# A change to a kernel

A Trainium2 kernel in raw Bass. Each change is traced through the code before it is run; then its result is given, and at the end why.

## The kernel

This version passes the check below. Parts that the changes do not touch are left out, as marked.

~~~python
import concourse.bass as bass
from concourse import mybir
from contextlib import ExitStack
import numpy as np
F32 = mybir.dt.float32
F16 = mybir.dt.float16
ALU = mybir.AluOpType
ACT = mybir.ActivationFunctionType
AX = mybir.AxisListType
P = 128
NB, SEQ, D = 128, 64, 128
HID = 512
HEADS, HD = 16, 8
TILES = NB * SEQ // P
G = 4
NG = TILES // G
SPG = G * P // SEQ
CH = HID // P
SLOT = 32
VW = 2 * (2 * HD + 1)
AVN = 96
EPS = 1e-5
MAGIC = 1.5 * 2 ** 23
HALF_MAGIC = 1.5 * 2 ** 10
C_CREDIT = 1
HBANK = (1, 2, 6, 7)
BACK_LAG = {"B": 3, "D": 3}
LEAD = 2
CBUF = 4
def wait(eng, sem, count):
    if not (isinstance(count, int) and count <= 0):
        eng.wait_ge(sem, count)
def run_stages(eng, bodies, between, extra):
    names = list(bodies)
    if names[0] != "A":
        for i in sorted(extra):
            extra[i]()
    def one(s, i):
        bodies[s](i, i % CBUF)
        if s == "A" and i in extra:
            extra[i]()
    for k, s in enumerate(names):
        if k == 0:
            one(s, -2)
            one(s, -1)
        for i in range(LEAD):
            one(s, i)
        with eng.Fori(0, (NG - 2 * LEAD) // CBUF) as j:
            for u in range(LEAD, LEAD + CBUF):
                bodies[s](CBUF * j + u, u % CBUF)
        for i in range(NG - LEAD, NG):
            one(s, i)
        for i in range(LEAD):
            if k + 1 < len(names):
                bodies[names[k + 1]](i - LEAD, (i - LEAD) % CBUF)
            one(s, NG + i)
        if k + 1 < len(names):
            between(names[k + 1])
def there(i):
    return not isinstance(i, int) or 0 <= i < NG
def program(nc, x, ctx_, w1a, conv_w, conv_b, w2a, w1b, w2b, tab, pads, out, stages="ABCD"):
    es = ExitStack()
    def sb(name, shape, dt=F32):
        return es.enter_context(nc.sbuf_tensor(name, shape, dt))
    def sem(name):
        return es.enter_context(nc.semaphore(name))
# ... lines 67 to 69 left out
    with es:
        X = sb("X", [P, TILES, D])
# ... lines 72 to 75 left out
        ident16 = pad16[:, 2 * HEADS * SLOT:]
# ... lines 77 to 103 left out
        ctxb = sb("ctxb", [P, CBUF, G, D])
# ... lines 105 to 123 left out
        rb = sb("rb", [P, G, D])
        qr = sb("qr", [P, G, D])
        kr = sb("kr", [P, G, D])
        qp = sb("qp", [P, 2, G, HEADS, SLOT], F16)
        kp = sb("kp", [P, 2, G, HEADS, SLOT], F16)
        vx = sb("vx", [P, 2, G, HEADS // 2 * VW + AVN - VW])
        qT4 = sb("qT4", [P, 2, 4, P], F16)
        kbd = sb("kbd", [P, G, 4, 2, 4, SEQ], F16)
        q2T = sb("q2T", [P, 2, 4, P], F16)
        pT = sb("pT", [P, 2, 2 * HID])
        nm = sb("nm", [P, 2, HEADS])
        rden = sb("rden", [P, HEADS // 2, 2])
        O = sb("O", [P, 2, G, D])
        ps = es.enter_context(nc.psum_tensor("ps", [P, 8, 512], F32))
        def bank16(b):
            return ps[:, b, :].bitcast(F16)
        x_in = [sem(f"x_in{k}") for k in range(3)]
# ... lines 141 to 145 left out
        ln_chain = {s: sem(f"ln_chain_{s}") for s in stages}
        var_ready = {s: sem(f"var_ready_{s}") for s in stages}
        rstd_ready = {s: sem(f"rstd_ready_{s}") for s in stages}
        n_ready = {s: sem(f"n_ready_{s}") for s in stages}
        x_done = {s: sem(f"x_done_{s}") for s in stages}
        before = {s: stages[k - 1] if k else None for k, s in enumerate(stages)}
        def stage_start(eng, s):
            eng.wait_ge(x_done[before[s]], NG + (C_CREDIT if before[s] == "C" else 0))
# ... lines 154 to 161 left out
        c_ctx = [sem(f"c_ctx{c}") for c in range(CBUF)]
        c_rope, c_qr, c_kr = sem("c_rope"), sem("c_qr"), sem("c_kr")
        c_hiq, c_hik, c_lo = sem("c_hiq"), sem("c_hik"), sem("c_lo")
        c_qtr, c_ktr, c_qT, c_kT, c_kTa = sem("c_qtr"), sem("c_ktr"), sem("c_qT"), sem("c_kT"), sem("c_kTa")
        c_s1, c_max, c_m = sem("c_s1"), sem("c_max"), sem("c_m")
        c_q2tr, c_q2T, c_s2, c_exp, c_av = sem("c_q2tr"), sem("c_q2T"), sem("c_s2"), sem("c_exp"), sem("c_av")
        c_rden, c_o, c_mh, c_vx = sem("c_rden"), sem("c_o"), sem("c_mh"), sem("c_vx")
        block = es.enter_context(nc.Block())
        def xs(i):
            return X[:, bass.ds(i * G, G), :]
        def xt_(i, t):
            return X[:, bass.ds(i * G + t, 1), :].rearrange("p a d -> p (a d)")
        def nth(i, c):
            return (i - c) // CBUF + 1
        def later(i, t, d):
            return i + (t + d) // G, (t + d) % G
        @block.sync
        def _(sp):
            def x_load(k, lo, hi):
                sp.dma_start(X[:, lo * G:hi * G, :], xg[:, lo * G:hi * G, :]).then_inc(x_in[k], 16)
            def ctx_load(i, arrived):
                sp.dma_start(ctxb[:, i, :, :], cg[:, i * G:(i + 1) * G, :]).then_inc(arrived[i], 16)
            def ctx_ring(arrived, used):
                with sp.Fori(0, NG // CBUF - 1) as j:
                    for c in range(CBUF):
                        sp.wait_ge(used, CBUF * j + (c + 1))
                        sp.dma_start(ctxb[:, c, :, :], cg[:, bass.ds(j * (CBUF * G) + (CBUF + c) * G, G), :]).then_inc(arrived[c], 16)
# ... lines 189 to 219 left out
        def _(v):
            V = nc.vector
# ... lines 222 to 225 left out
            def weight_sums():
                v.wait_ge(sets, 1)
                v.wait_ge(w_in, 6 * 16)
                V.tensor_reduce(wsum[:, :], wall[:, :, :], AX.X, ALU.add, apply_absolute_value=True).then_inc(w_abs, 1)
# ... lines 230 to 251 left out
            def weight_conv():
                for hl in range(2):
                    for k in range(3):
                        for c in range(CH):
                            t = V.tensor_scalar(wk[:, hl, k, c, :], tern[:, 0, c * D:(c + 1) * D],
                                                cwhl[:, hl, c, k:k + 1], None, ALU.mult)
                t.then_inc(w_ready, 1)
            def ln_stats(s, i):
                wait(v, n_ready[s], i)
                if isinstance(i, int) and i < LEAD and before[s]:
                    v.wait_ge(x_done[before[s]], i + 1 + (C_CREDIT if before[s] == "C" else 0))
                if isinstance(i, int) and not before[s]:
                    for k in {0: [0], 2: [1], 3: [2]}.get(i, []):
                        v.wait_ge(x_in[k], 16)
                for t in range(G):
                    o = V.bn_stats(stats[:, t, :], xt_(i, t))
                o.then_inc(ln_chain[s], 1)
                v.wait_ge(ln_chain[s], 2 * i + 1)
                V.tensor_copy(spare[:, :], stats[:, 0, 0:1])
                for t in range(G):
                    o = V.bn_aggr(mv[:, t, :], stats[:, t, :])
                o.then_inc(ln_chain[s], 1)
                v.wait_ge(ln_chain[s], 2 * i + 2)
                V.tensor_scalar(nmean[:, :], mv[:, :, 0], -1.0, None, ALU.mult)
                V.tensor_scalar(veps[:, :], mv[:, :, 1], EPS, None, ALU.add).then_inc(var_ready[s], 1)
            def a_evac(i):
                v.wait_ge(a_ntr, i + 1)
                wait(v, a_x1, i)
                V.tensor_copy(nT[:, :, :], ps[:, 0, :].rearrange("p (t q) -> p t q", t=G)).then_inc(a_nT, 1)
            def a_body(i, c):
                if there(i + 2):
# ... lines 283 to 295 left out
            def ffn(s):
# ... lines 297 to 300 left out
                def in_abs(i, p):
                    v.wait_ge(n_ready[s], i + 1)
                    V.tensor_reduce(nabs[:, :], n[:, p, :, :], AX.X, ALU.max, apply_absolute_value=True).then_inc(w["q_chain"], 1)
                def scale_in(i, p):
                    v.wait_ge(w["q_chain"], qc * i + 1)
                    V.tensor_scalar(nabs[:, :], nabs[:, :], 1e-5, 1.0 / 127.0, ALU.max, ALU.mult).then_inc(w["q_chain"], 1)
                    v.wait_ge(w["q_chain"], qc * i + 2)
                    V.reciprocal(qs[:, :], nabs[:, :]).then_inc(w["q_chain"], 1)
                    if s == "D":
                        V.tensor_scalar(rsc[:, p, :], nabs[:, :], wscale[:, m1:m1 + 1], None, ALU.mult).then_inc(w["in_scale"], 1)
# ... lines 311 to 324 left out
                def hid_max(i, t):
                    T = 4 * i + t
                    v.wait_ge(w["hid_act"], T + 1)
                    V.tensor_reduce(habs[:, t:t + 1], h[:, t, :], AX.X, ALU.max, apply_absolute_value=True).then_inc(w["h_chain"], 1)
                def hid_scale(i, t):
                    T = 4 * i + t
                    v.wait_ge(w["h_chain"], 2 * T + 1)
                    V.tensor_scalar(hinv[:, t:t + 1], habs[:, t:t + 1], 1e-5, 1.0 / 127.0, ALU.max, ALU.mult).then_inc(w["h_chain"], 1)
                    v.wait_ge(w["h_chain"], 2 * T + 2)
                    V.reciprocal(hs[:, t:t + 1], hinv[:, t:t + 1]).then_inc(w["h_scale"], 1)
                def add_out(i, p):
                    v.wait_ge(w["o_done"], i + 1)
                    for t in range(G):
                        xt = xt_(i, t)
                        o = V.scalar_tensor_tensor(xt, ps[:, 4 + p, t * D:(t + 1) * D], hr[:, G * p + t:G * p + t + 1], xt, ALU.mult, ALU.add)
                    o.then_inc(x_done[s], 1)
                def body(i, c):
                    p = c % 2
                    if there(i - 2):
                        add_out(i - 2, p)
                    if there(i + 1):
                        in_abs(i + 1, 1 - p)
                        scale_in(i + 1, 1 - p)
                        quant_in(i + 1, 1 - p)
                    if there(i):
                        hid_max(i, 0)
                        hid_scale(i, 0)
                    if there(i):
                        hid_max(i, 1)
                        hid_scale(i, 1)
                    if there(i + 2):
                        ln_stats(s, i + 2)
                    if there(i):
                        hid_max(i, 2)
                        hid_scale(i, 2)
                    if there(i):
                        hid_max(i, 3)
                        hid_scale(i, 3)
                return body
            def c_stage():
                def evac_k(T, u):
                    v.wait_ge(c_ktr, T + 1)
                    wait(v, c_s2, T - 3)
                    for g_ in range(3):
                        rows = slice(SLOT * g_, SLOT * (g_ + 1))
                        o = V.tensor_copy(kbd[rows, u, :, :, g_, :].rearrange("p r b j -> p (r b) j"),
                                          bank16(4)[rows, 0:HID].rearrange("p (u j) -> p u j", j=SEQ))
                    o.then_inc(c_kT, 1)
                def maxima(T, p, t):
                    v.wait_ge(c_s1, T + 1)
                    V.tensor_reduce(nm[:, t % 2, :], ps[:, 0:2, :].rearrange("p a (u j) -> p (a u) j", j=SEQ),
                                    AX.X, ALU.max, negate=True).then_inc(c_max, 1)
                    v.wait_ge(c_max, T + 1)
                    V.tensor_copy(qp[:, p, t, :, 28], nm[:, t % 2, :]).then_inc(c_mh, 1)
                    v.wait_ge(c_mh, T + 1)
                    V.tensor_tensor(qp[:, p, t, :, 29], nm[:, t % 2, :], qp[:, p, t, :, 28], ALU.subtract).then_inc(c_m, 1)
                def normalise(T, p, t, i):
                    v.wait_ge(c_av, T + 1)
                    av = ps[:, 6, 0:HEADS // 2 * VW].rearrange("p (h b w) -> p h b w", h=HEADS // 2, b=2)
                    V.reciprocal(rden[:, :, :], av[:, :, :, 2 * HD]).then_inc(c_rden, 1)
                    if t == 0:
                        wait(v, x_done["C"], C_CREDIT + (i - 1))
                    v.wait_ge(c_rden, T + 1)
                    for b in range(2):
                        for hp in range(2):
                            src = slice(SEQ * hp, SEQ * (hp + 1))
                            o = V.tensor_tensor(
                                O[SEQ * b:SEQ * (b + 1), p, t, :].rearrange("p (h w d) -> p h w d", w=2, d=HD)[:, :, hp, :],
                                av[src, :, b, HD * hp:HD * (hp + 1)],
                                rden[src, :, b:b + 1].broadcast_to([SEQ, HEADS // 2, HD]), ALU.mult)
                    o.then_inc(c_o, 1)
                def body(i, c):
                    p = c % 2
                    for t in range(G):
                        T = G * i + t
                        if there(i - 1):
                            normalise(T - 4, 1 - p, t, i - 1)
                        g1_, t1 = later(i, t, 1)
                        if there(g1_):
                            evac_k(T + 1, t1)
                        if t == 0 and there(i + 2):
                            ln_stats("C", i + 2)
                        if there(i):
                            maxima(T, p, t)
                return body
            bodies = {s: a_body if s == "A" else c_stage() if s == "C" else ffn(s) for s in stages}
            run_stages(v, bodies, lambda s: stage_start(v, s), {-2: weight_sums, -1: weight_scales, 0: weight_ternary, 1: weight_conv,
                                                                17: lambda: v.wait_ge(zeros, 6)})
        @block.gpsimd
        def _(g):
            POOL = nc.gpsimd
            def power(s, i):
                g.wait_ge(var_ready[s], i + 1)
                POOL.tensor_tensor(rstd[:, :], veps[:, :], mhalf[:, :], ALU.pow).then_inc(rstd_ready[s], 1)
                g.wait_ge(rstd_ready[s], 2 * i + 1)
                POOL.tensor_tensor(nbias[:, :], nmean[:, :], rstd[:, :], ALU.mult).then_inc(rstd_ready[s], 1)
            def a_body(i, c):
                if there(i + 2):
                    power("A", i + 2)
            def ffn(s):
                w = f[s]
                lag = BACK_LAG[s]
                m2 = 1 if s == "B" else 3
                def low(i):
                    g.wait_ge(w["v_hi"], i + 1)
                    POOL.tensor_tensor(vhl[:, 1, :, :], vq[:, :, :], vhl[:, 0, :, :], ALU.subtract).then_inc(w["front"], 1)
                def quant_in(i, p):
                    g.wait_ge(w["in_scale"], i + 1)
                    wait(g, w["front_tr"], i)
                    POOL.tensor_tensor(spare2[:, :], qs[:, 0:1], qs[:, 0:1], ALU.mult)
                    for t in range(G):
                        o = POOL.tensor_scalar(vhl[:, 0, t, :], n[:, p, t, :], qs[:, t:t + 1], HALF_MAGIC, ALU.mult, ALU.add)
                    o.then_inc(w["front"], 1)
                def quant(i, t, p):
                    T = 4 * i + t
                    g.wait_ge(w["h_scale"], T + 1)
                    wait(g, w["h_tr"], T - 3)
                    POOL.tensor_tensor(hr[:, G * p + t:G * p + t + 1], hinv[:, t:t + 1], wscale[:, m2:m2 + 1], ALU.mult)
                    POOL.tensor_scalar(hq[:, t, :], h[:, t, :], hs[:, t:t + 1], HALF_MAGIC, ALU.mult, ALU.add).then_inc(w["h_q"], 1)
                def body(i, c):
                    p = c % 2
                    if there(i + 1):
                        if s == "B":
                            low(i + 1)
                        else:
                            quant_in(i + 1, 1 - p)
                    if there(i):
                        quant(i, 0, p)
                    if there(i):
                        quant(i, 1, p)
                    if there(i + 2):
                        power(s, i + 2)
                    if there(i):
                        quant(i, 2, p)
                        quant(i, 3, p)
                return body
            def c_stage():
                def rope(i, src, cos, sin):
                    def table(a):
                        return a.unsqueeze(1).broadcast_to([P, G, D])
                    POOL.tensor_tensor(ra[:, :, :], src, table(cos), ALU.mult)
                    for w in range(2):
                        for t in range(G):
                            s_ = src[:, t, :].rearrange("p (h w d) -> p h w d", w=2, d=HD // 2)[:, :, 1 - w, :]
                            t_ = sin.rearrange("p (h w d) -> p h w d", w=2, d=HD // 2)[:, :, w, :]
                            d_ = rb[:, t, :].rearrange("p (h w d) -> p h w d", w=2, d=HD // 2)[:, :, w, :]
                            o = POOL.tensor_tensor(d_, s_, t_, ALU.mult)
                    o.then_inc(c_rope, 1)
                def rope_q(i, p):
                    g.wait_ge(n_ready["C"], i + 1)
                    rope(i, n[:, p, :, :], cosq, sinq)
                    g.wait_ge(c_rope, 2 * i + 2)
                    wait(g, c_lo, 2 * i)
                    POOL.tensor_tensor(qr[:, :, :], ra[:, :, :], rb[:, :, :], ALU.add).then_inc(c_qr, 1)
                    g.wait_ge(c_qr, i + 1)
                def rope_k(i, c):
                    g.wait_ge(c_ctx[c], 16 * nth(i, c))
                    rope(i, ctxb[:, c, :, :], cosk, sink)
                    g.wait_ge(c_rope, 2 * i + 1)
                    wait(g, c_lo, 2 * i - 1)
                    POOL.tensor_tensor(kr[:, :, :], ra[:, :, :], rb[:, :, :], ALU.add).then_inc(c_kr, 1)
                    g.wait_ge(c_kr, i + 1)
                g.sem_inc(x_done["C"], C_CREDIT)
                def add(i, p):
                    g.wait_ge(c_o, 4 * i + 4)
                    POOL.tensor_tensor(xs(i), xs(i), O[:, p, :, :], ALU.add).then_inc(x_done["C"], 1)
                def low_k(i, p):
                    g.wait_ge(c_hik, i + 1)
                    POOL.tensor_tensor(kp[:, p, :, :, 16:24].rearrange("p t h d -> p (t h) d"), kr[:, :, :].rearrange("p t (h d) -> p (t h) d", d=HD),
                                       kp[:, p, :, :, 0:8].rearrange("p t h d -> p (t h) d"), ALU.subtract).then_inc(c_lo, 1)
                def low_q(i, p):
                    g.wait_ge(c_hiq, i + 1)
                    POOL.tensor_tensor(qp[:, p, :, :, 8:16].rearrange("p t h d -> p (t h) d"), qr[:, :, :].rearrange("p t (h d) -> p (t h) d", d=HD),
                                       qp[:, p, :, :, 0:8].rearrange("p t h d -> p (t h) d"), ALU.subtract).then_inc(c_lo, 1)
                def body(i, c):
                    p = c % 2
                    if there(i + 1):
                        low_k(i + 1, 1 - p)
                    if there(i + 2):
                        power("C", i + 2)
                        rope_k(i + 2, (c + 2) % CBUF)
                    if there(i + 1):
                        low_q(i + 1, 1 - p)
                    if there(i + 2):
                        rope_q(i + 2, p)
                    if there(i - 1):
                        add(i - 1, 1 - p)
                return body
            POOL.memset(spare2[:, :], 0.0)
            POOL.memset(mhalf[:, :], -0.5).then_inc(zeros, 1)
            g.wait_ge(zeros, 1)
            def zero_taps():
                POOL.memset(vT[:, :, :, :, :, :], 0.0).then_inc(zeros, 1)
            def zero_keys():
                POOL.memset(kbd[:, :, :, :, :, :], 0.0).then_inc(zeros, 1)
            def value_constants():
                POOL.memset(vx[:, :, :, :], 0.0).then_inc(zeros, 1)
                g.wait_ge(zeros, 4)
                for b in range(2):
                    POOL.memset(vx[SEQ * b:SEQ * (b + 1), :, :, 0:HEADS // 2 * VW].rearrange(
                        "p a t (h w) -> p (a t) h w", w=VW)[:, :, :, b * (2 * HD + 1) + 2 * HD], 1.0).then_inc(zeros, 1)
                g.wait_ge(zeros, 6)
# ... lines 527 to 529 left out
        def _(a):
            S = nc.scalar
# ... lines 532 to 537 left out
            def ln_apply(s, i, p):
                a.wait_ge(rstd_ready[s], 2 * i + 2)
                for t in range(G):
                    o = S.activation(n[:, p, t, :], xt_(i, t), ACT.Identity, bias=nbias[:, t:t + 1], scale=rstd[:, t:t + 1])
                o.then_inc(n_ready[s], 1)
# ... lines 543 to 554 left out
            def ffn(s):
                w = f[s]
                lag = BACK_LAG[s]
                taps = 3 if s == "B" else 1
                def front(i, p, tap):
                    a.wait_ge(w["front_tr"], i + 1)
                    if s == "B":
                        src = bank16(0).rearrange("p (b q) -> p b q", q=SEQ)
                        dst = vT[:, p, tap, :, :, :].rearrange("p a b q -> p (a b) q")
                        o = S.copy(dst[:, :, max(1 - tap, 0):SEQ + min(1 - tap, 0)],
                                   src[:, :, max(tap - 1, 0):SEQ + min(tap - 1, 0)])
                    else:
                        o = S.activation(qT[:, p, :, :], bank16(0)[:, 0:HID].rearrange("p (t q) -> p t q", t=G), ACT.Copy, bias=-HALF_MAGIC)
                    o.then_inc(w["front_T"], 1)
                def act(i, t, p):
                    T = 4 * i + t
                    a.wait_ge(w["hid"], T + 1)
                    wait(a, w["h_q"], T - 3)
                    if s == "B":
                        S.activation(h[:, t, :], ps[:, HBANK[t], :], ACT.Silu, scale=wscale[:, 0:1]).then_inc(w["hid_act"], 1)
                    else:
                        S.activation(h[:, t, :], ps[:, HBANK[t], :], ACT.Gelu, scale=rsc[:, p, t:t + 1]).then_inc(w["hid_act"], 1)
                def back(T, k):
                    a.wait_ge(w["h_tr"], T + 1)
                    S.activation(hqT[:, k, :, :], bank16(3)[:, k * HID:(k + 1) * HID].rearrange("p (c q) -> p c q", c=CH), ACT.Copy, bias=-HALF_MAGIC).then_inc(w["h_T"], 1)
                def body(i, c):
                    p = c % 2
                    for t in range(G):
                        T = G * i + t
                        if t == 3 and there(i + 1):
                            for tap in range(min(taps, 2)):
                                front(i + 1, 1 - p, tap)
                        if there(i):
                            act(i, t, p)
                        if t == 3 and there(i + 1) and s == "B":
                            front(i + 1, 1 - p, 2)
                        if there(later(i, t, -lag)[0]):
                            back(T - lag, (t - lag) % 2)
                        if t == 3 and there(i + 2):
                            ln_apply(s, i + 2, p)
                return body
            def c_stage():
                def high_q(i, p):
                    a.wait_ge(c_qr, i + 1)
                    wait(a, c_q2tr, 4 * (i - 1))
                    q3 = qr[:, :, :].rearrange("p t (h d) -> p (t h) d", d=HD)
                    qd = qp[:, p, :, :, :].rearrange("p t h s -> p (t h) s")
                    S.copy(qd[:, :, 0:8], q3)
                    S.copy(qd[:, :, 16:24], q3).then_inc(c_hiq, 1)
                def high_k(i, p):
                    a.wait_ge(c_kr, i + 1)
                    wait(a, c_ktr, 4 * (i - 1))
                    k3 = kr[:, :, :].rearrange("p t (h d) -> p (t h) d", d=HD)
                    kd = kp[:, p, :, :, :].rearrange("p t h s -> p (t h) s")
                    S.copy(kd[:, :, 0:8], k3)
                    S.copy(kd[:, :, 8:16], k3).then_inc(c_hik, 1)
                def values(i, p, c, b):
                    if b == 0:
                        a.wait_ge(c_kr, i + 1)
                        wait(a, c_av, 4 * (i - 1))
                    if True:
                        for t in range(G):
                            rows = slice(SEQ * b, SEQ * (b + 1))
                            w = 2 * HD + 1
                            o = S.copy(vx[rows, p, t, 0:HEADS // 2 * VW].rearrange("p (h w) -> p h w", w=VW)[:, :, b * w:b * w + 2 * HD],
                                       ctxb[rows, c, t, :].rearrange("p (h w) -> p h w", w=2 * HD))
                    if b == 1:
                        o.then_inc(c_vx, 1)
                def evac_k(T, u):
                    a.wait_ge(c_ktr, T + 1)
                    wait(a, c_s2, T - 3)
                    S.copy(kbd[3 * SLOT:, u, :, :, 3, :].rearrange("p r b j -> p (r b) j"),
                           bank16(4)[3 * SLOT:, 0:HID].rearrange("p (u j) -> p u j", j=SEQ)).then_inc(c_kTa, 1)
                def evac_q(T, k):
                    a.wait_ge(c_qtr, T + 1)
                    wait(a, c_s1, T - 1)
                    S.copy(qT4[:, k, :, :].rearrange("p r q -> p (r q)"), bank16(7)[:, 0:HID]).then_inc(c_qT, 1)
                def evac_q2(T, k):
                    a.wait_ge(c_q2tr, T + 1)
                    wait(a, c_s2, T - 1)
                    S.copy(q2T[:, k, :, :].rearrange("p r q -> p (r q)"), bank16(5)[:, 0:HID]).then_inc(c_q2T, 1)
                def exps(T, k):
                    a.wait_ge(c_s2, T + 1)
                    wait(a, c_av, T - 1)
                    S.activation(pT[:, k, :].rearrange("p (g q) -> p g q", g=2), ps[:, 2:4, :], ACT.Exp).then_inc(c_exp, 1)
                def body(i, c):
                    p = c % 2
                    for t in range(G):
                        T = G * i + t
                        g1_, t1 = later(i, t, 1)
                        if there(g1_):
                            evac_k(T + 1, t1)
                            evac_q(T + 1, t1 % 2)
                        if there(later(i, t, -1)[0]):
                            evac_q2(T - 1, (t - 1) % 2)
                        if there(later(i, t, -2)[0]):
                            exps(T - 2, t % 2)
                        if there(i + 1):
                            if t == 0:
                                high_k(i + 1, 1 - p)
                            if t == 1:
                                high_q(i + 1, 1 - p)
                            if t >= 2:
                                values(i + 1, 1 - p, (c + 1) % CBUF, t - 2)
                        if t == 1 and there(i + 2):
                            ln_apply("C", i + 2, p)
                return body
            def weight_evac():
                a.wait_ge(w_tr, 1)
                for b in range(3):
                    S.copy(convT[:, :, :, :].rearrange("p a k n -> p (a k n)")[:, b * 1024:(b + 1) * 1024], bank16(4 + b))
                S.copy(wT[:, 0:2, :].rearrange("p a n -> p (a n)"), bank16(7))
                S.copy(wT[:, 2, :], bank16(2)[:, 0:HID]).then_inc(w_ev, 1)
                a.wait_ge(zeros, 6)
                a.wait_ge(slots_in, 2 * 2 * G * 16)
# ... lines 670 to 672 left out
        def _(t_):
            T_ = nc.tensor
            t_.wait_ge(tab_in, 16)
            def weight_total():
                t_.wait_ge(sets, 1)
                t_.wait_ge(w_abs, 1)
                T_.matmul(ps[:, 7, 0:4], ones[:, :], wsum[:, :], start=True, stop=True).then_inc(w_tot, 1)
# ... lines 680 to 691 left out
            def last_weight_transposes():
                for c in range(CH):
                    o = T_.transpose(bank16(2)[:, c * P:(c + 1) * P], tern[:, 3, c * P:(c + 1) * P], ident16)
                o.then_inc(w_tr, 1)
            def weights_there():
                t_.wait_ge(w_ev, 1)
                t_.wait_ge(bias_in, 16)
# ... lines 699 to 723 left out
            def ffn(s):
# ... lines 725 to 728 left out
                def front(i, p):
                    t_.wait_ge(w["front"], i + 1)
                    wait(t_, w["front_T"], taps * i)
                    for hl in range(2 if s == "B" else 1):
                        for t in range(G):
                            o = T_.transpose(bank16(0)[:, (hl * G + t) * P:(hl * G + t + 1) * P], vhl[:, hl, t, :], ident16)
                    o.then_inc(w["front_tr"], 1)
                def hidden(i, t, p):
                    T = 4 * i + t
# ... lines 738 to 753 left out
                def tr_back(T, t):
                    k = t % 2
                    t_.wait_ge(w["h_q"], T + 1)
                    wait(t_, w["h_T"], T - 1)
                    for c in range(CH):
                        o = T_.transpose(bank16(3)[:, (k * CH + c) * P:(k * CH + c + 1) * P], hq[:, t, c * P:(c + 1) * P], ident16)
                    o.then_inc(w["h_tr"], 1)
# ... lines 761 to 770 left out
                def body(i, c):
                    p = c % 2
                    for t in range(G):
                        T = G * i + t
                        if there(i):
                            hidden(i, t, p)
                        g3, t3 = later(i, t, -lag - 1)
                        if there(g3):
                            mm2(T - lag - 1, t3, g3, p if t > lag else 1 - p)
                        g2, t2 = later(i, t, -lag)
                        if there(g2):
                            tr_back(T - lag, t2)
                        if t == 2 and there(i + 1):
                            front(i + 1, 1 - p)
                return body
            def c_stage():
                def tr(src, bank, p, t, done):
                    for r in range(4):
                        o = T_.transpose(bank16(bank)[:, r * P:(r + 1) * P], src[:, p, t, 4 * r:4 * r + 4, :].rearrange("p h s -> p (h s)"), ident16)
                    o.then_inc(done, 1)
                def tr_kq(T, p, t, i):
                    if t == 0:
                        t_.wait_ge(c_lo, 2 * i + 2)
                    wait(t_, c_kT, T)
                    wait(t_, c_kTa, T)
                    tr(kp, 4, p, t, c_ktr)
                    wait(t_, c_qT, T)
                    tr(qp, 7, p, t, c_qtr)
                def s1(T, k, t):
                    t_.wait_ge(c_kT, T + 1)
                    t_.wait_ge(c_kTa, T + 1)
                    t_.wait_ge(c_qT, T + 1)
                    wait(t_, c_max, T)
                    for r in range(4):
                        for b in range(2):
                            c = slice(SEQ * b, SEQ * (b + 1))
                            o = T_.matmul(ps[c, r // 2, (r % 2) * 4 * SEQ:(r % 2 + 1) * 4 * SEQ], qT4[:, k, r, c],
                                          kbd[:, t, r, b, :, :].rearrange("p h j -> p (h j)"), start=True, stop=True)
                    o.then_inc(c_s1, 1)
                def tr_q2(T, p, t):
                    t_.wait_ge(c_m, T + 1)
                    wait(t_, c_q2T, T)
                    tr(qp, 5, p, t, c_q2tr)
                def s2(T, k, t):
                    t_.wait_ge(c_q2T, T + 1)
                    wait(t_, c_exp, T)
                    for r in range(4):
                        for b in range(2):
                            c = slice(SEQ * b, SEQ * (b + 1))
                            for h_ in range(4):
                                at = ((r % 2) * 4 + h_) * SEQ
                                o = T_.matmul(ps[c, 2 + r // 2, at:at + SEQ], kbd[:, t, r, b, h_, :], q2T[:, k, r, c],
                                              start=True, stop=True)
                    o.then_inc(c_s2, 1)
                def av(T, k, p, t):
                    t_.wait_ge(c_exp, T + 1)
                    wait(t_, c_o, T)
                    for q in range(HEADS // 2):
                        o = T_.matmul(ps[:, 6, q * VW:q * VW + AVN], pT[:, k, q * P:(q + 1) * P], vx[:, p, t, q * VW:q * VW + AVN],
                                      start=True, stop=True)
                    o.then_inc(c_av, 1)
                def body(i, c):
                    p = c % 2
                    for t in range(G):
                        T = G * i + t
                        if there(i):
                            s1(T, t % 2, t)
                        g1_, t1 = later(i, t, 1)
                        if there(g1_):
                            tr_kq(T + 1, p if t1 else 1 - p, t1, g1_)
                        gm, tm = later(i, t, -1)
                        if there(gm):
                            tr_q2(T - 1, p if t else 1 - p, tm)
                        gm, tm = later(i, t, -2)
                        if there(gm):
                            s2(T - 2, t % 2, tm)
                        gm, tm = later(i, t, -3)
                        if there(gm):
                            if tm == 0:
                                t_.wait_ge(c_vx, gm + 1)
                            av(T - 3, tm % 2, p if t == 3 else 1 - p, tm)
                return body
# ... lines 853 to 855 left out
def constants():
# ... lines 857 to 861 left out
    cos = np.tile(np.cos(emb), (2, HEADS)).astype(f4)
    sin = np.tile(np.sin(emb) * sign, (2, HEADS)).astype(f4)
# ... lines 864 to 868 left out
    hi = b.astype(f2)
    lo = (b - hi.astype(f4)).astype(f2)
# ... lines 871 to 878 left out
_INS = ["x", "ctx_1024", "L0_ffn_w1", "L0_ffn_conv_w", "L0_ffn_conv_b", "L0_ffn_w2", "L1_ffn_w1", "L1_ffn_w2"]
def kernel(**inputs):
# ... lines 881 to 885 left out
    for name, a in [(m, np.ascontiguousarray(inputs[m])) for m in _INS] + [("rope_tables", tab), ("operand_pads", pads)]:
        arrays[f"in_{name}"] = a
        args.append(nc.dram_tensor(f"in_{name}", a.shape, mybir.dt.from_np(a.dtype), kind="ExternalInput").ap())
    args.append(nc.dram_tensor("out_0", (NB, SEQ, D), F32, kind="ExternalOutput").ap())
# ... lines 890 to 892 left out
~~~

## The check

Each version is built for the chip and then run in the instruction-level simulator with its race detector on. The run must end, and the outputs must be finite and agree with the reference within bounds. A version can fail by a data race, a semaphore race, a deadlock, NaN or inf, wrong values, a read of memory that it has not written, or a refusal by the build. The simulator fills memory that was never written with NaN and refuses most reads of bytes that still belong to an earlier tile. The race detector takes semaphore waits and drains, with what follows from them, as order. Queue order serves between TensorE's matmuls and transposes, except in the row-tile case below; on another engine it does not order a compute instruction's write after an earlier compute instruction's read, whatever the distance. It also counts as data races, when nothing orders them, two engines on one PSUM bank and 32-partition quadrant, reads included; two matmuls from different row tiles of one tiling mode into one bank and quadrant; and two Pool instructions in which different Q7 cores both read or both write the same 16 partitions, the cores being counted from each operand's start partition. A wait on an engine's compute instruction covers its earlier compute instructions. Most reads of SBUF or PSUM bytes last written under another tensor's name are refused, padding included.

## Change 1, to the kernel above

~~~diff
--- before.py
+++ after.py
@@ -50,11 +50,12 @@
                 bodies[s](CBUF * j + u, u % CBUF)
         for i in range(NG - LEAD, NG):
             one(s, i)
-        for i in range(LEAD):
-            if k + 1 < len(names):
-                bodies[names[k + 1]](i - LEAD, (i - LEAD) % CBUF)
-            one(s, NG + i)
         if k + 1 < len(names):
+            bodies[names[k + 1]](-2, -2 % CBUF)
+        one(s, NG)
+        one(s, NG + 1)
+        if k + 1 < len(names):
+            bodies[names[k + 1]](-1, -1 % CBUF)
             between(names[k + 1])
 def there(i):
     return not isinstance(i, int) or 0 <= i < NG
@@ -127,12 +128,11 @@
         qp = sb("qp", [P, 2, G, HEADS, SLOT], F16)
         kp = sb("kp", [P, 2, G, HEADS, SLOT], F16)
         vx = sb("vx", [P, 2, G, HEADS // 2 * VW + AVN - VW])
-        qT4 = sb("qT4", [P, 2, 4, P], F16)
+        qqT = sb("qqT", [P, 2, 2, 4, P], F16)
         kbd = sb("kbd", [P, G, 4, 2, 4, SEQ], F16)
-        q2T = sb("q2T", [P, 2, 4, P], F16)
         pT = sb("pT", [P, 2, 2 * HID])
         nm = sb("nm", [P, 2, HEADS])
-        rden = sb("rden", [P, HEADS // 2, 2])
+        rden = sb("rden", [P, 2, HEADS // 2, 2])
         O = sb("O", [P, 2, G, D])
         ps = es.enter_context(nc.psum_tensor("ps", [P, 8, 512], F32))
         def bank16(b):
@@ -162,9 +162,9 @@
         c_ctx = [sem(f"c_ctx{c}") for c in range(CBUF)]
         c_rope, c_qr, c_kr = sem("c_rope"), sem("c_qr"), sem("c_kr")
         c_hiq, c_hik, c_lo = sem("c_hiq"), sem("c_hik"), sem("c_lo")
-        c_qtr, c_ktr, c_qT, c_kT, c_kTa = sem("c_qtr"), sem("c_ktr"), sem("c_qT"), sem("c_kT"), sem("c_kTa")
+        c_qtr, c_ktr, c_qqT, c_kT, c_kTa = sem("c_qtr"), sem("c_ktr"), sem("c_qqT"), sem("c_kT"), sem("c_kTa")
         c_s1, c_max, c_m = sem("c_s1"), sem("c_max"), sem("c_m")
-        c_q2tr, c_q2T, c_s2, c_exp, c_av = sem("c_q2tr"), sem("c_q2T"), sem("c_s2"), sem("c_exp"), sem("c_av")
+        c_s2, c_exp, c_av = sem("c_s2"), sem("c_exp"), sem("c_av")
         c_rden, c_o, c_mh, c_vx = sem("c_rden"), sem("c_o"), sem("c_mh"), sem("c_vx")
         block = es.enter_context(nc.Block())
         def xs(i):
@@ -256,16 +256,19 @@
                             t = V.tensor_scalar(wk[:, hl, k, c, :], tern[:, 0, c * D:(c + 1) * D],
                                                 cwhl[:, hl, c, k:k + 1], None, ALU.mult)
                 t.then_inc(w_ready, 1)
-            def ln_stats(s, i):
-                wait(v, n_ready[s], i)
-                if isinstance(i, int) and i < LEAD and before[s]:
-                    v.wait_ge(x_done[before[s]], i + 1 + (C_CREDIT if before[s] == "C" else 0))
-                if isinstance(i, int) and not before[s]:
-                    for k in {0: [0], 2: [1], 3: [2]}.get(i, []):
-                        v.wait_ge(x_in[k], 16)
-                for t in range(G):
+            def ln_sums(s, i, tiles):
+                if 0 in tiles:
+                    wait(v, n_ready[s], i)
+                    if isinstance(i, int) and i < LEAD and before[s]:
+                        v.wait_ge(x_done[before[s]], i + 1 + (C_CREDIT if before[s] == "C" else 0))
+                    if isinstance(i, int) and not before[s]:
+                        for k in {0: [0], 2: [1], 3: [2]}.get(i, []):
+                            v.wait_ge(x_in[k], 16)
+                for t in tiles:
                     o = V.bn_stats(stats[:, t, :], xt_(i, t))
-                o.then_inc(ln_chain[s], 1)
+                if G - 1 in tiles:
+                    o.then_inc(ln_chain[s], 1)
+            def ln_moments(s, i):
                 v.wait_ge(ln_chain[s], 2 * i + 1)
                 V.tensor_copy(spare[:, :], stats[:, 0, 0:1])
                 for t in range(G):
@@ -274,6 +277,9 @@
                 v.wait_ge(ln_chain[s], 2 * i + 2)
                 V.tensor_scalar(nmean[:, :], mv[:, :, 0], -1.0, None, ALU.mult)
                 V.tensor_scalar(veps[:, :], mv[:, :, 1], EPS, None, ALU.add).then_inc(var_ready[s], 1)
+            def ln_stats(s, i):
+                ln_sums(s, i, range(G))
+                ln_moments(s, i)
             def a_evac(i):
                 v.wait_ge(a_ntr, i + 1)
                 wait(v, a_x1, i)
@@ -370,18 +376,20 @@
                         o = V.tensor_copy(kbd[rows, u, :, :, g_, :].rearrange("p r b j -> p (r b) j"),
                                           bank16(4)[rows, 0:HID].rearrange("p (u j) -> p u j", j=SEQ))
                     o.then_inc(c_kT, 1)
-                def maxima(T, p, t):
+                def maxima(T, t):
                     v.wait_ge(c_s1, T + 1)
                     V.tensor_reduce(nm[:, t % 2, :], ps[:, 0:2, :].rearrange("p a (u j) -> p (a u) j", j=SEQ),
                                     AX.X, ALU.max, negate=True).then_inc(c_max, 1)
+                def maxima_high(T, p, t):
                     v.wait_ge(c_max, T + 1)
                     V.tensor_copy(qp[:, p, t, :, 28], nm[:, t % 2, :]).then_inc(c_mh, 1)
+                def maxima_low(T, p, t):
                     v.wait_ge(c_mh, T + 1)
                     V.tensor_tensor(qp[:, p, t, :, 29], nm[:, t % 2, :], qp[:, p, t, :, 28], ALU.subtract).then_inc(c_m, 1)
+                def inverse_sums(T, t):
+                    v.wait_ge(c_av, T + 1)
+                    V.reciprocal(rden[:, t % 2, :, :], values_out(t)[:, :, :, 2 * HD]).then_inc(c_rden, 1)
                 def normalise(T, p, t, i):
-                    v.wait_ge(c_av, T + 1)
-                    av = ps[:, 6, 0:HEADS // 2 * VW].rearrange("p (h b w) -> p h b w", h=HEADS // 2, b=2)
-                    V.reciprocal(rden[:, :, :], av[:, :, :, 2 * HD]).then_inc(c_rden, 1)
                     if t == 0:
                         wait(v, x_done["C"], C_CREDIT + (i - 1))
                     v.wait_ge(c_rden, T + 1)
@@ -390,22 +398,33 @@
                             src = slice(SEQ * hp, SEQ * (hp + 1))
                             o = V.tensor_tensor(
                                 O[SEQ * b:SEQ * (b + 1), p, t, :].rearrange("p (h w d) -> p h w d", w=2, d=HD)[:, :, hp, :],
-                                av[src, :, b, HD * hp:HD * (hp + 1)],
-                                rden[src, :, b:b + 1].broadcast_to([SEQ, HEADS // 2, HD]), ALU.mult)
+                                values_out(t)[src, :, b, HD * hp:HD * (hp + 1)],
+                                rden[src, t % 2, :, b:b + 1].broadcast_to([SEQ, HEADS // 2, HD]), ALU.mult)
                     o.then_inc(c_o, 1)
+                def values_out(t):
+                    return ps[:, 6 + t % 2, 0:HEADS // 2 * VW].rearrange("p (h b w) -> p h b w", h=HEADS // 2, b=2)
                 def body(i, c):
                     p = c % 2
                     for t in range(G):
                         T = G * i + t
-                        if there(i - 1):
-                            normalise(T - 4, 1 - p, t, i - 1)
                         g1_, t1 = later(i, t, 1)
                         if there(g1_):
                             evac_k(T + 1, t1)
-                        if t == 0 and there(i + 2):
-                            ln_stats("C", i + 2)
                         if there(i):
-                            maxima(T, p, t)
+                            maxima(T, t)
+                        if there(i - 1):
+                            inverse_sums(T - 4, t)
+                        if there(i):
+                            maxima_high(T, p, t)
+                        if there(i - 1):
+                            normalise(T - 4, 1 - p, t, i - 1)
+                        if there(i):
+                            maxima_low(T, p, t)
+                        if there(i + 2):
+                            if t < 2:
+                                ln_sums("C", i + 2, (2 * t, 2 * t + 1))
+                            if t == 2:
+                                ln_moments("C", i + 2)
                 return body
             bodies = {s: a_body if s == "A" else c_stage() if s == "C" else ffn(s) for s in stages}
             run_stages(v, bodies, lambda s: stage_start(v, s), {-2: weight_sums, -1: weight_scales, 0: weight_ternary, 1: weight_conv,
@@ -463,12 +482,10 @@
                     def table(a):
                         return a.unsqueeze(1).broadcast_to([P, G, D])
                     POOL.tensor_tensor(ra[:, :, :], src, table(cos), ALU.mult)
+                    def part(a, w):
+                        return a.rearrange("p t (h w d) -> p t h w d", w=2, d=HD // 2)[:, :, :, w, :]
                     for w in range(2):
-                        for t in range(G):
-                            s_ = src[:, t, :].rearrange("p (h w d) -> p h w d", w=2, d=HD // 2)[:, :, 1 - w, :]
-                            t_ = sin.rearrange("p (h w d) -> p h w d", w=2, d=HD // 2)[:, :, w, :]
-                            d_ = rb[:, t, :].rearrange("p (h w d) -> p h w d", w=2, d=HD // 2)[:, :, w, :]
-                            o = POOL.tensor_tensor(d_, s_, t_, ALU.mult)
+                        o = POOL.tensor_tensor(part(rb[:, :, :], w), part(src, 1 - w), part(table(sin), w), ALU.mult)
                     o.then_inc(c_rope, 1)
                 def rope_q(i, p):
                     g.wait_ge(n_ready["C"], i + 1)
@@ -499,14 +516,12 @@
                 def body(i, c):
                     p = c % 2
                     if there(i + 1):
+                        rope_q(i + 1, 1 - p)
                         low_k(i + 1, 1 - p)
-                    if there(i + 2):
-                        power("C", i + 2)
-                        rope_k(i + 2, (c + 2) % CBUF)
-                    if there(i + 1):
                         low_q(i + 1, 1 - p)
                     if there(i + 2):
-                        rope_q(i + 2, p)
+                        rope_k(i + 2, (c + 2) % CBUF)
+                        power("C", i + 2)
                     if there(i - 1):
                         add(i - 1, 1 - p)
                 return body
@@ -596,7 +611,7 @@
             def c_stage():
                 def high_q(i, p):
                     a.wait_ge(c_qr, i + 1)
-                    wait(a, c_q2tr, 4 * (i - 1))
+                    wait(a, c_qtr, 4 * (i - 1) + 2)
                     q3 = qr[:, :, :].rearrange("p t (h d) -> p (t h) d", d=HD)
                     qd = qp[:, p, :, :, :].rearrange("p t h s -> p (t h) s")
                     S.copy(qd[:, :, 0:8], q3)
@@ -608,31 +623,26 @@
                     kd = kp[:, p, :, :, :].rearrange("p t h s -> p (t h) s")
                     S.copy(kd[:, :, 0:8], k3)
                     S.copy(kd[:, :, 8:16], k3).then_inc(c_hik, 1)
-                def values(i, p, c, b):
-                    if b == 0:
-                        a.wait_ge(c_kr, i + 1)
-                        wait(a, c_av, 4 * (i - 1))
-                    if True:
-                        for t in range(G):
-                            rows = slice(SEQ * b, SEQ * (b + 1))
-                            w = 2 * HD + 1
-                            o = S.copy(vx[rows, p, t, 0:HEADS // 2 * VW].rearrange("p (h w) -> p h w", w=VW)[:, :, b * w:b * w + 2 * HD],
-                                       ctxb[rows, c, t, :].rearrange("p (h w) -> p h w", w=2 * HD))
-                    if b == 1:
-                        o.then_inc(c_vx, 1)
+                def values(i, p, c):
+                    a.wait_ge(c_kr, i + 1)
+                    wait(a, c_av, G * (i - 1))
+                    for b in range(2):
+                        rows = slice(SEQ * b, SEQ * (b + 1))
+                        w = 2 * HD + 1
+                        o = S.copy(vx[rows, p, :, 0:HEADS // 2 * VW].rearrange("p t (h w) -> p t h w", w=VW)[:, :, :, b * w:b * w + 2 * HD],
+                                   ctxb[rows, c, :, :].rearrange("p t (h w) -> p t h w", w=2 * HD))
+                    o.then_inc(c_vx, 1)
                 def evac_k(T, u):
                     a.wait_ge(c_ktr, T + 1)
                     wait(a, c_s2, T - 3)
                     S.copy(kbd[3 * SLOT:, u, :, :, 3, :].rearrange("p r b j -> p (r b) j"),
                            bank16(4)[3 * SLOT:, 0:HID].rearrange("p (u j) -> p u j", j=SEQ)).then_inc(c_kTa, 1)
-                def evac_q(T, k):
-                    a.wait_ge(c_qtr, T + 1)
-                    wait(a, c_s1, T - 1)
-                    S.copy(qT4[:, k, :, :].rearrange("p r q -> p (r q)"), bank16(7)[:, 0:HID]).then_inc(c_qT, 1)
-                def evac_q2(T, k):
-                    a.wait_ge(c_q2tr, T + 1)
-                    wait(a, c_s2, T - 1)
-                    S.copy(q2T[:, k, :, :].rearrange("p r q -> p (r q)"), bank16(5)[:, 0:HID]).then_inc(c_q2T, 1)
+                def evac_qq(T, k, q, q2):
+                    a.wait_ge(c_qtr, T + 2)
+                    wait(a, c_s1, T)
+                    wait(a, c_s2, T - 2)
+                    lo, hi = 0 if q else 1, 2 if q2 else 1
+                    S.copy(qqT[:, k, lo:hi, :, :].rearrange("p a r q -> p (a r q)"), bank16(5)[:, lo * HID:hi * HID]).then_inc(c_qqT, 1)
                 def exps(T, k):
                     a.wait_ge(c_s2, T + 1)
                     wait(a, c_av, T - 1)
@@ -644,9 +654,9 @@
                         g1_, t1 = later(i, t, 1)
                         if there(g1_):
                             evac_k(T + 1, t1)
-                            evac_q(T + 1, t1 % 2)
-                        if there(later(i, t, -1)[0]):
-                            evac_q2(T - 1, (t - 1) % 2)
+                        gm = later(i, t, -1)[0]
+                        if there(g1_) or there(gm):
+                            evac_qq(T, (t + 1) % 2, there(g1_), there(gm))
                         if there(later(i, t, -2)[0]):
                             exps(T - 2, t % 2)
                         if there(i + 1):
@@ -654,9 +664,9 @@
                                 high_k(i + 1, 1 - p)
                             if t == 1:
                                 high_q(i + 1, 1 - p)
-                            if t >= 2:
-                                values(i + 1, 1 - p, (c + 1) % CBUF, t - 2)
-                        if t == 1 and there(i + 2):
+                            if t == 2:
+                                values(i + 1, 1 - p, (c + 1) % CBUF)
+                        if t == 3 and there(i + 2):
                             ln_apply("C", i + 2, p)
                 return body
             def weight_evac():
@@ -784,49 +794,51 @@
                             front(i + 1, 1 - p)
                 return body
             def c_stage():
-                def tr(src, bank, p, t, done):
+                def tr(src, bank, half, p, t, done):
                     for r in range(4):
-                        o = T_.transpose(bank16(bank)[:, r * P:(r + 1) * P], src[:, p, t, 4 * r:4 * r + 4, :].rearrange("p h s -> p (h s)"), ident16)
-                    o.then_inc(done, 1)
-                def tr_kq(T, p, t, i):
+                        o = T_.transpose(bank16(bank)[:, half * HID + r * P:half * HID + (r + 1) * P], src[:, p, t, 4 * r:4 * r + 4, :].rearrange("p h s -> p (h s)"), ident16)
+                    if done:
+                        o.then_inc(done, 1)
+                def tr_k(T, p, t, i):
                     if t == 0:
                         t_.wait_ge(c_lo, 2 * i + 2)
+                        if isinstance(i, int) and i == 0 and before["C"]:
+                            stage_start(t_, "C")
                     wait(t_, c_kT, T)
                     wait(t_, c_kTa, T)
-                    tr(kp, 4, p, t, c_ktr)
-                    wait(t_, c_qT, T)
-                    tr(qp, 7, p, t, c_qtr)
+                    tr(kp, 4, 0, p, t, c_ktr)
+                def tr_q(T, p, t, done):
+                    tr(qp, 5, 0, p, t, done)
+                def tr_q2(T, p, t, done):
+                    t_.wait_ge(c_m, T + 1)
+                    tr(qp, 5, 1, p, t, done)
                 def s1(T, k, t):
                     t_.wait_ge(c_kT, T + 1)
                     t_.wait_ge(c_kTa, T + 1)
-                    t_.wait_ge(c_qT, T + 1)
+                    t_.wait_ge(c_qqT, T + 1)
                     wait(t_, c_max, T)
                     for r in range(4):
                         for b in range(2):
                             c = slice(SEQ * b, SEQ * (b + 1))
-                            o = T_.matmul(ps[c, r // 2, (r % 2) * 4 * SEQ:(r % 2 + 1) * 4 * SEQ], qT4[:, k, r, c],
+                            o = T_.matmul(ps[c, r // 2, (r % 2) * 4 * SEQ:(r % 2 + 1) * 4 * SEQ], qqT[:, k, 0, r, c],
                                           kbd[:, t, r, b, :, :].rearrange("p h j -> p (h j)"), start=True, stop=True)
                     o.then_inc(c_s1, 1)
-                def tr_q2(T, p, t):
-                    t_.wait_ge(c_m, T + 1)
-                    wait(t_, c_q2T, T)
-                    tr(qp, 5, p, t, c_q2tr)
                 def s2(T, k, t):
-                    t_.wait_ge(c_q2T, T + 1)
+                    t_.wait_ge(c_qqT, T + 3)
                     wait(t_, c_exp, T)
                     for r in range(4):
                         for b in range(2):
                             c = slice(SEQ * b, SEQ * (b + 1))
                             for h_ in range(4):
                                 at = ((r % 2) * 4 + h_) * SEQ
-                                o = T_.matmul(ps[c, 2 + r // 2, at:at + SEQ], kbd[:, t, r, b, h_, :], q2T[:, k, r, c],
+                                o = T_.matmul(ps[c, 2 + r // 2, at:at + SEQ], kbd[:, t, r, b, h_, :], qqT[:, k, 1, r, c],
                                               start=True, stop=True)
                     o.then_inc(c_s2, 1)
                 def av(T, k, p, t):
                     t_.wait_ge(c_exp, T + 1)
-                    wait(t_, c_o, T)
+                    wait(t_, c_o, T - 1)
                     for q in range(HEADS // 2):
-                        o = T_.matmul(ps[:, 6, q * VW:q * VW + AVN], pT[:, k, q * P:(q + 1) * P], vx[:, p, t, q * VW:q * VW + AVN],
+                        o = T_.matmul(ps[:, 6 + k, q * VW:q * VW + AVN], pT[:, k, q * P:(q + 1) * P], vx[:, p, t, q * VW:q * VW + AVN],
                                       start=True, stop=True)
                     o.then_inc(c_av, 1)
                 def body(i, c):
@@ -836,11 +848,15 @@
                         if there(i):
                             s1(T, t % 2, t)
                         g1_, t1 = later(i, t, 1)
+                        gm, tm = later(i, t, -1)
                         if there(g1_):
-                            tr_kq(T + 1, p if t1 else 1 - p, t1, g1_)
-                        gm, tm = later(i, t, -1)
+                            tr_k(T + 1, p if t1 else 1 - p, t1, g1_)
+                        if there(g1_) or there(gm):
+                            wait(t_, c_qqT, T + 1)
+                        if there(g1_):
+                            tr_q(T + 1, p if t1 else 1 - p, t1, None if there(gm) else c_qtr)
                         if there(gm):
-                            tr_q2(T - 1, p if t else 1 - p, tm)
+                            tr_q2(T - 1, p if t else 1 - p, tm, c_qtr)
                         gm, tm = later(i, t, -2)
                         if there(gm):
                             s2(T - 2, t % 2, tm)
~~~

### Trace

1. The hunks, in order.
- `run_stages`: the tail becomes next(-2), s(NG), s(NG+1), next(-1), on every engine.
- Buffers: `qqT` replaces `qT4` and `q2T`; `rden` gets two slots.
- Semaphores: `c_qqT` replaces `c_qT` and `c_q2T`; `c_q2tr` is gone.
- DVE: `ln_stats` is split in two; `maxima` is split in three; `inverse_sums` is new; attention output goes to bank `6 + t % 2`; the body is reordered.
- Pool: each rope half becomes one operation; `rope_q(i + 1)` and `power` move.
- ACT: `high_q` waits on `c_qtr`; `values` is merged; `evac_qq` reads bank 5; `ln_apply` moves to t=3.
- PE: `tr_k`, `tr_q` and `tr_q2` share bank 5; `stage_start` enters `tr_k`; `s2` waits `T + 3`; `av` waits `T - 1` on `c_o`.

2. `c_qtr` counts. NG is 16, so T runs 0..63. At PE step -1, `tr_q(0)` increments, since gm is absent: 1. Step 0 `tr_q(1)`: 2. Step 1 emits `tr_q(2)` with done None, then `tr_q2(0)`: 3. Steps 63 and 64 have only `tr_q2`: 65, then 66. After step T the value is T+2, which is what `a.wait_ge(c_qtr, T + 2)` asks. A wait on the later transpose covers the earlier ones.

3. `c_qqT` counts. ACT runs `evac_qq` at steps -1..64, reaching T+2 after step T. `s1(T)` waits T+1, which is evacuation T-1, the one carrying q(T). `s2(T')` waits T'+3, which is evacuation T'+1, carrying q2(T'). `s2(63)` waits 66, and 66 is reached.

4. Slots of `qqT`. Step T writes slot (T+1)%2 with q(T+1) and q2(T-1). `s1(T)` reads T%2, and `s2(T-2, t % 2)` reads the parity of q2(T-2). Is a slot overwritten early? Its old q(T-1) was read by s1(T-1), covered by `wait(a, c_s1, T)`; its old q2(T-3) by s2(T-3), covered by `wait(a, c_s2, T - 2)`. Both close exactly.

5. Bank 5 holds two fp16 halves, 2 KiB. PE rewrites it at step T after `wait(t_, c_qqT, T + 1)`, the evacuation of step T-1. So PE and ACT never overlap there. At steps -1 and 0, hi=1, and at 63 and 64, lo=1, so no unwritten or dead half is evacuated. Transposes overwrite rather than accumulate, so sharing the bank leaves values intact.

6. Banks 6 and 7. `av(T)` writes bank 6+T%2 after `c_o >= T-1`, that is normalise(T-2), the previous user of that bank. `inverse_sums` waits `c_av >= T+1` and reads the same parity. Its `rden` slot was read by normalise(T-2); `c_av` T+1 follows PE's wait for that, so this same-engine write after read has a real chain.

7. `nm` slots: `maxima(T)` overwrites what `maxima_low(T-2)` reads. `c_s1(T)` follows `c_qqT` T+1, evacuation T-1, `c_qtr` T+1, `tr_q2(T-2)` and its wait `c_m >= T-1`. Ordered. Column 28 of `qp` is written after `c_max`, which follows s1(T), hence tr_q(T)'s read. `maxima_low` keeps its `c_mh` wait.

8. `high_q(i+1)` overwrites the `qp` half of group i-1, last read by tr_q2(4i-1) at PE step 4i, when `c_qtr` is 4i+2. The wait is 4((i+1)-1)+2, the same number. `low_q` follows through `c_hiq`.

9. Pool. Order: rope_k(0); rope_q(0), low_k(0), low_q(0), rope_k(1); rope_q(1). `c_rope` gives 1, 2, 3, 4 against waits 1, 2, 3, 4. For i=1 `rope_q` waits `c_lo` 2 and `rope_k` waits 1; both are already met, and they cover the readers of `qr` and `kr`. The reuse of `ra` and `rb` follows the waits on `c_qr` and `c_kr`. Is n(i) overwritten early by `ln_apply(i+2)`? It needs `power(i+2)`, issued after rope_q(i) and its `c_qr` wait. Closed.
The merged operands are [P, 4, 16, 4]: three free dimensions at most, which fit the three 3-D patterns, the partition being separate. The two halves write disjoint bytes from the same start partition.

10. `values` writes vx [64, 4, 8, 16] at start partition 0 or 64, three free dimensions; its wait `G * (i - 1)` on `c_av` keeps the old number. One `c_vx` per group remains, as before.

11. LN. `ln_sums` runs tiles 0,1 then 2,3; only the second call increments `ln_chain`, covering the first. Counts 2i+1 and 2i+2 are unchanged. The wait on `n_ready` stays before the first write. `power` waits `var_ready` and so cannot overwrite `rstd` before ACT has read the previous one.

12. Deadlock, steady trip i. DVE t=0 needs `n_ready` i+2 from ACT body i-1, t=3, which needs power(i+1) in Pool body i-1, which needs DVE moments at body i-1, t=2. Pool's rope_q(i+1) needs the same `n_ready`. ACT's high_q(i+1) at t=1 needs `c_qr`; low_q(i+1) then feeds tr_k(4i+4) at PE step 4i+3. Pool power(i+2) needs DVE t=2; add(i-1) needs normalise(4i-1) at DVE t=3. ACT values at t=2 needs av(4i-1), PE step 4i+2, which needs exps(4i-1) at ACT step 4i+1. Within one step, PE needs `c_m` T and `c_qqT` T+1, both from step T-1; DVE's inverse_sums(T-4) needs PE step T-1. No cycle.

13. B to C. PE's C(-1) waits `x_done["B"] >= 16`; DVE issues add_out(15) in B(17), before C(-1). This also clears banks 4 and 5. Pool C(-2) now does rope_k(0) before power; it needs only `c_ctx[0]`, whose first load is on unprinted sync lines. ACT C(-2) needs that power, PE C(-2) is empty. At C(-1), high_k(0) and high_q(0) precede evac_qq(-1), feeding `c_lo` 2. It advances.

14. C to D. D(-2) overwrites `stats` and `nmean` after C's group 15. Is power(C,15) finished? DVE has passed `c_s1` for T of at least 60, which follows `c_lo` 32 and rope_q(15), hence `n_ready` 16. Ordered. D hidden uses banks 6 and 7 through `HBANK`, last read by normalise(62) and (63), while PE only waited `c_o` 62. D's group-0 scale is produced on DVE in D(-1), after C(17); Pool's `quant_in` waits `in_scale`, `front` goes to PE and ACT's front_T comes back. That chain covers the reads, although `hidden` itself is partly left out.

15. A to B only moves B(-1) later. Parts of a_body, hidden, mm2, quant_in and the weight helpers are left out; nothing printed makes an A(17) action need a B(-1) one. Space: `qqT` equals the two old buffers, and `rden` adds 64 bytes per partition.

16. Weighing. No fault was found. The riskiest new access is the alternating output bank with the looser `wait(t_, c_o, T - 1)`, closed by the parity of `6 + t % 2`, and at the stage end by the `in_scale` chain. Remaining risk is in unprinted extras and operand shapes. The forecast is a pass.

Verdict before the run: it passes the check (chance of passing: 82 in 100).

### Result

The version passed the check.

## Why change 1 passed

A near version deadlocked:

~~~text
DeadlockException: Deadlock detected!
simulate(): machine quiescent with 34 timeline(s) still parked — deadlock:
  core 0 I-10424: parked on SemWait { wait: SyncWait { sync_type: semaphore, id: 203, ant_name: Some("c_vx"), wait_mode: sem_ge_reg, wait_value: None, wait_reg: Some("SP_tmp_154") }, receive_overhead_ns: 0 }
  core 0 I-1618: parked on SemWait { wait: SyncWait { sync_type: semaphore, id: 188, ant_name: Some("c_ktr"), wait_mode: sem_ge_imm, wait_value: Some(1), wait_reg: None }, receive_overhead_ns: 7 }
[cut]
~~~

From that version to this one (the hunks that bear on the fault; 12 others are left out):

~~~diff
--- before.py
+++ after.py
@@ -51,9 +51,10 @@
         for i in range(NG - LEAD, NG):
             one(s, i)
-        for i in range(LEAD):
-            if k + 1 < len(names):
-                bodies[names[k + 1]](i - LEAD, (i - LEAD) % CBUF)
-            one(s, NG + i)
         if k + 1 < len(names):
+            bodies[names[k + 1]](-2, -2 % CBUF)
+        one(s, NG)
+        one(s, NG + 1)
+        if k + 1 < len(names):
+            bodies[names[k + 1]](-1, -1 % CBUF)
             between(names[k + 1])
 def there(i):
~~~

The riskiest place is the move from stage B to stage C. On PE, `C(-1)` reaches `tr_k` for tile 0. There `stage_start(t_, "C")` waits for `x_done["B"]` to reach 16, because `tr_q` then writes bank 5, which `add_out(15)` reads (`4 + p`, p = 1). The sixteenth increment is issued by DVE in `B(17)`.

In this version the tail calls `one(s, NG + 1)` before `bodies[names[k + 1]](-1, ...)`. DVE therefore issues `add_out(15)` before its own `C(-1)`, and PE can proceed.

The near version already had the `stage_start` wait but kept the loop order C(-2), B(16), C(-1), B(17). DVE in `C(-1)` runs `evac_k(0)`, whose `c_ktr >= 1` needs PE's tile-0 key transpose. PE waits for `x_done["B"]` 16, and DVE would reach that only after `C(-1)`. The message shows a wait on `c_ktr` for value 1. It names no engine, so DVE is likely, though ACT's `evac_k(0)` has the same wait. The `c_vx` wait on a register with an `SP_tmp` name is likely the context ring stalled behind it.

The deciding rule comes from the code: each engine runs its queue in order, so a wait must not precede, on its own engine, the instruction that its signaller needs. The kernel before the change had the old order, but its `tr_kq` had no `stage_start`.

On a chip. No chip run of this version is shown, and a pass in the simulator leaves that open.

The trace in hindsight. The forecast was right. Step 13 decided it: PE's C(-1) waits for `x_done["B"] >= 16`, and DVE issues `add_out(15)` in B(17), ahead of C(-1). The recounts of `c_qtr` and `c_qqT` (both end at 66), `c_rope` and the `high_q` wait agree with the code. One statement is false: step 1 says that `tr_k`, `tr_q` and `tr_q2` share bank 5, but `tr_k` writes bank 4 (`tr(kp, 4, 0, p, t, c_ktr)`) and only `tr_q` and `tr_q2` share bank 5. Nothing later in the trace rests on it. Step 16 ranked the alternating output bank as riskiest, while the near version broke at the stage order. The pass settles, for the simulator, the doubts left on unprinted extras and operand shapes. Step 14 leaned on `hidden`, and step 13 on sync lines for `c_ctx[0]`, both left out.

To carry over. When a stage's prologue gains a wait on the previous stage's last result, check on every engine that the instruction producing that result is issued before any prologue instruction that depends on the waiting engine.
